# A change to a kernel

A Trainium2 kernel in raw Bass. Each change is traced through the code before it is run; then its result is given, and at the end why.

## The inputs

From the reference program:

~~~python
kernel_name = 'mk_perceiver_d1_seqx_r4_9ce5fa'
~~~

The reference program's inputs, by name, type and shape:

~~~text
x: float32 [2, 256, 256]
ctx_1024: float32 [2, 4096, 256]
L0_xattn_Wq: float32 [256, 1024]
L0_xattn_bq: float32 [1024]
L0_xattn_Wk: float32 [256, 1024]
L0_xattn_bk: float32 [1024]
L0_xattn_Wv: float32 [256, 1024]
L0_xattn_bv: float32 [1024]
L0_xattn_Wo: float32 [1024, 256]
L0_xattn_bo: float32 [256]
L0_attn_W_q: float32 [256, 256]
L0_attn_W_k: float32 [256, 256]
L0_attn_W_v: float32 [256, 256]
L0_attn_W_o: float32 [256, 256]
L0_attn_W_down_kv: float32 [256, 64]
L0_attn_W_up_k: float32 [64, 256]
L0_attn_W_up_v: float32 [64, 256]
L0_ffn_w_gate: float32 [704, 256]
L0_ffn_w_up: float32 [704, 256]
L0_ffn_w_down: float32 [256, 704]
~~~

## The kernel

This version passes the check below. Parts that the changes do not touch are left out, as marked.

~~~python
from contextlib import ExitStack
import concourse.bass as bass
from concourse import mybir
ALU = mybir.AluOpType
ACT = mybir.ActivationFunctionType
AX = mybir.AxisListType
F32 = mybir.dt.float32
F32R = mybir.dt.float32r
P = 128
def cross_attention(nc, x, ctx, Wq, bq, Wk, bk, Wv, bv, Wo, ident, y):
    B, S, D = x.shape
    CTX = ctx.shape[1]
    KT = D // P
    HD = 64
    H = Wq.shape[1] // HD
    QT = S // P
    CH = 1024
    NCH = CTX // CH
    PIECE = 512
    NP = CTX // PIECE
    PAIRS = H // 2
    STEPS = 2 * NCH
# ... lines 23 to 28 stand in the diff
    EPS = 1e-5
    assert STEPS == NP and TB * QT == 8
    with ExitStack() as st:
        def ps(name, shape):
            return st.enter_context(nc.psum_tensor(name, shape, F32))
        def tile(name, shape, dt=F32):
            return st.enter_context(nc.sbuf_tensor(name, shape, dt))
        def sem(name):
            return st.enter_context(nc.semaphore(name))
        psS = ps("psS", [P, QT, CH])
        psT = ps("psT", [P, 2, 512])
        psO = ps("psO", [P, 512])
# ... lines 41 to 67 stand in the diff
        negM = tile("negM", [P, 2 * QT])
        dif = tile("dif", [P, 2, QT, NCH])
        edif = tile("edif", [P, 2, QT, NCH])
        le = tile("le", [P, 2, QT, NCH])
        L = tile("L", [P, 2 * QT])
        rL = tile("rL", [P, 2 * QT])
        wts = tile("wts", [P, 2, QT, NCH])
        oweighed = tile("oweighed", [P, NCH, 2 * HD])
# ... lines 76 to 101 stand in the diff
            sem(n) for n in ("negM_ok", "dif_ok", "edif_ok", "le_ok", "L_ok", "rL_ok", "wts_ok"))
        post_ps, comb = sem("post_ps"), sem("comb")
        o2_ps, o2_ok, y_ps, y_ok = sem("o2_ps"), sem("o2_ok"), sem("y_ps"), sem("y_ok")
        def wait(eng, s, val):
            if isinstance(val, int) and val <= 0:
                return
            eng.wait_ge(s, val)
# ... lines 109 to 117 left out
        def piece_of(g, c, b, s):
            if s < NP - LEAD:
                return g, c, b, s + LEAD, True
            if isinstance(g, int) and c == PAIRS - 1:
                return g + 1, 0, b + 1, s + LEAD - NP, b + 1 < B
            return g + 1, c + 1, b, s + LEAD - NP, True
        def is_first(g):
# ... lines 125 to 134 stand in the diff
        def _(sp):
            sp.dma_start(y[:, :, :], x.rearrange("b (t p) d -> p (b t) d", p=P)).then_inc(s_x, 16)
            for n in range(3):
                sp.dma_start(staging[n], ctx_t[0, n]).then_inc(ctx_in[n], 16)
            def load_w(g, c):
                for k, (w, s, used) in enumerate(((Wk, raw_k, wk_ok), (Wv, raw_v, wv_ok), (Wq, raw_q, wq_ok))):
                    wait(sp, used, g * (4 if w is Wq else 2))
# ... lines 142 to 149 stand in the diff
            for half in range(2):
                sp.dma_start(bqT[half * HD:(half + 1) * HD, :], bq.rearrange("(h d) -> d h", d=HD), allow_slow_non_contiguous=True)\
                    .then_inc(s_bias, 16)
            for n in range(3, NP):
                sp.wait_ge(prep_ps, KT * (n - 2))
                sp.dma_start(staging[n % 3], ctx_t[0, n]).then_inc(ctx_in[n % 3], 16)
            def body(g, c, b):
# ... lines 157 to 159 left out
                if preps(g, b):
                    for n in range(NP):
                        sp.wait_ge(prep_ps, 2 * ((b + 1) * NP + n))
                        sp.dma_start(cst[:, :, :], ctx_t[b + 1, n]).then_inc(ctx_in[0], 16)
                wait(sp, y_ps, g)
                sp.dma_start(wo[:, :], Wo[bass.ds(c * P, P), :]).then_inc(wo_in, 16)
            pairs(sp, body)
# ... lines 167 to 173 stand in the diff
            def split_w(g, k, w_s, raw, done):
                wait(pool, raw, 16 * (g + 1))
                src = wraw[:, k, :, :]
                pool.tensor_copy(w_s[:, 0, :, :], src).then_inc(done, 1)
                wait(pool, done, 2 * g + 1)
                pool.tensor_tensor(w_s[:, 1, :, :], src, w_s[:, 0, :, :].bitcast(F32), ALU.subtract)\
                    .then_inc(done, 1)
                wait(pool, done, 2 * g + 2)
            def split_wq(g):
# ... lines 183 to 187 left out
                for twin in range(2):
                    pool.tensor_tensor(wq_s[:, 1, :, :, twin, :], src, wq_s[:, 0, :, :, 0, :].bitcast(F32),
                                       ALU.subtract).then_inc(wq_ok, 1)
                wait(pool, wq_ok, 4 * g + 4)
            def split_piece(m, slot):
                wait(pool, kraw_ok, m + 1)
                raw = kraw[:, slot % 2, :]
                pool.tensor_copy(khi[:, :], raw[:, :]).then_inc(khi_ok, 1)
                wait(pool, khi_ok, m + 1)
# ... lines 197 to 205 stand in the diff
            split_w(0, 1, wv_s, raw_v, wv_ok)
            split_wq(0)
            for m in range(LEAD):
                split_piece(m, m)
            def body(g, c, b):
                for s in range(STEPS):
                    n = g * STEPS + s
                    pg, _, _, slot, some = piece_of(g, c, b, s)
                    if s == NP - LEAD - 1 and not is_last(g):
                        wait(pool, vt_ps, n + LEAD + 1)
                        split_w(g + 1, 1, wv_s, raw_v, wv_ok)
                        wait(pool, k_ps, n + LEAD + 1)
                        split_w(g + 1, 0, wk_s, raw_k, wk_ok)
                    if s == NP - LEAD + 1 and not is_last(g):
                        wait(pool, q_ps, g + 1)
# ... lines 221 to 225 left out
        def _(pe):
            mm = pe.matmul
            def scores(n, s, qt, g):
                c, h = s // 2, s % 2
                if qt == 0:
                    if h == 0:
                        wait(pe, k_split, 4 * (n + 2))
                    if s == 0:
                        wait(pe, q_ok, 2 * (g + 1))
                wait(pe, exp_ok, 2 * (n - 1) + qt + 1)
# ... lines 236 to 243 stand in the diff
                    wait(pe, exp_ok, 2 * n + 2)
                wait(pe, pl_ok, 4 * n + t - 1)
# ... lines 246 to 252 stand in the diff
                wait(pe, pl_ok, 4 * n + t + 1)
                if t == 0:
                    wait(pe, oc_ok, n)
                if h == 0:
# ... lines 257 to 263 stand in the diff
                last.then_inc(av_ok, 1)
            def project(w_s, w_ok, pg, slot, done):
                if slot == 0:
                    wait(pe, w_ok, 2 * pg + 2)
                for i, (a, x_) in enumerate(((0, ctxT_hi), (1, ctxT_hi), (0, ctxT_lo))):
                    for kt in range(KT):
                        last = mm(psW[:, :], w_s[:, a, kt, :], x_[:, kt, slot * PIECE:(slot + 1) * PIECE],
                                  start=(i == 0 and kt == 0), stop=(i == 2 and kt == KT - 1))
                last.then_inc(done, 1)
            def turn_v():
                for k in range(KPP):
                    last = pe.transpose(psW[:, k * P:(k + 1) * P], vraw[:, k * P:(k + 1) * P], ident[:, :])
                last.then_inc(v_ps, 1)
            def project_q(g, b):
                wait(pe, wq_ok, 4 * g + 4)
                for h in range(2):
                    for i, (a, x_) in enumerate(((0, xnT_hi), (1, xnT_hi), (0, xnT_lo))):
                        for kt in range(KT):
                            last = mm(psW[:, h * S:(h + 1) * S],
                                      wq_s[:, a, kt, h, :, :].rearrange("p a d -> p (a d)"),
                                      x_[:, kt, b * S:(b + 1) * S],
                                      start=(i == 0 and kt == 0), stop=(i == 2 and kt == KT - 1))
                last.then_inc(q_ps, 1)
            def turn_ctx(arrived, count, src, kt, dst):
                wait(pe, arrived, count)
                for k in range(KPP):
                    last = pe.transpose(dst[:, k * P:(k + 1) * P], src[:, k, kt * P:(kt + 1) * P], ident[:, :])
# ... lines 291 to 297 stand in the diff
                    last = pe.transpose(psW[:, qt * P:(qt + 1) * P], on[:, qt, :], ident[:, :])
                last.then_inc(o2_ps, 1)
            def project_o(g):
                wait(pe, wo_in, 16 * (g + 1))
                for qt in range(QT):
                    last = mm(psW[:, qt * D:(qt + 1) * D], o2T[:, qt * P:(qt + 1) * P], wo[:, :],
                              start=True, stop=True)
                last.then_inc(y_ps, 1)
            pe.wait_ge(ident_ok, 1)
            for kt in range(KT):
                pe.wait_ge(xn_ok, B * QT)
# ... lines 309 to 311 left out
            for n in range(NP):
                for kt in range(KT):
                    i = KT * n + kt
                    if i == 2:
                        pe.wait_ge(xnT_l, KT)
                    wait(pe, prep_l, i - len(prep_banks) + 1)
                    turn_ctx(ctx_in[n % 3], 16 * (n // 3 + 1), staging[n % 3], kt, prep_banks[i % len(prep_banks)])
            pe.wait_ge(xnT_l, KT)
# ... lines 320 to 326 stand in the diff
                project(wk_s, wk_ok, 0, m, k_ps)
                pe.wait_ge(kraw_ok, m + 1)
                turn_v()
            pe.wait_ge(prep_l, 2 * NP)
            for qt in range(QT):
                scores(0, 0, qt, 0)
            def body(g, c, b):
                for s in range(STEPS):
                    n = g * STEPS + s
                    pg, _, _, slot, some = piece_of(g, c, b, s)
                    last_step = is_last(g) and s == STEPS - 1
                    if not last_step:
                        for qt in range(QT):
                            scores(n + 1, (s + 1) % STEPS, qt, g + 1 if s == STEPS - 1 else g)
                    turn(n, 0)
# ... lines 342 to 356 stand in the diff
                        project(wv_s, wv_ok, pg, slot, vt_ps)
                    turn(n, 2)
                    values(n, s, 0)
# ... lines 360 to 408 stand in the diff
                            turn_ctx(ctx_in[0], 16 * (3 + s + 1), cst, kt, psW)
            pairs(pe, body)
            wait(pe, oc_ok, N)
            wait(pe, y_ok, GP - 1)
            wait(pe, v_lo, N)
            for k, (h, qt) in enumerate(((0, 0), (0, 1), (1, 0), (1, 1))):
                wait(pe, comb, 8 * (GP - 1) + 2 * k - 1 if k else 0)
                post(GP - 1, h, qt)
            pe.wait_ge(comb, 8 * GP)
            turn_o(GP - 1)
            pe.wait_ge(o2_ok, GP)
            project_o(GP - 1)
        @block.scalar
        def _(act):
            def split_hi(dst, src, done):
                act.activation(dst, src, ACT.Copy).then_inc(done, 1)
            def exp(n, s, qt, g):
# ... lines 426 to 455 stand in the diff
            def p_hi(n, t):
                wait(act, t_ok, 4 * n + t + 1)
                wait(act, av_ok, 4 * n + t - TB + 1)
# ... lines 459 to 476 stand in the diff
                v_hi_(m, m)
            for qt in range(QT):
                exp(0, 0, qt, 0)
            def body(g, c, b):
                for s in range(STEPS):
                    n = g * STEPS + s
                    pg, _, _, slot, some = piece_of(g, c, b, s)
# ... lines 484 to 513 stand in the diff
                            prep_hi((b + 1) * NP + s, kt, s, psW[:, :])
            pairs(act, body)
            o2(GP - 1)
        @block.vector
        def _(dve):
            def maximum(n, s, qt, g):
                c, h = s // 2, s % 2
                wait(dve, s_ok, 2 * n + qt + 1)
                dve.tensor_reduce(negm[:, h, qt, c:c + 1], psS[:, qt, :], AX.X, ALU.max, negate=True)\
                   .then_inc(max_ok, 1)
            def p_lo(n, t):
                wait(dve, ph_ok, 4 * n + t + 1)
                dve.tensor_tensor(pT_lo[:, t, :], psT[:, t % 2, :], pT_hi[:, t, :].bitcast(F32), ALU.subtract)\
# ... lines 527 to 541 stand in the diff
                dve.tensor_tensor(ctxT_lo[:, kt, keys], src, ctxT_hi[:, kt, keys].bitcast(F32), ALU.subtract)\
                   .then_inc(prep_l, 1)
            def weigh(g):
                v4 = lambda a: a[:, :, :, :].rearrange("p h q c -> p (h q) c")
                wide = lambda a: a[:, :].unsqueeze(2).to_broadcast([P, 2 * QT, NCH])
                wait(dve, max_ok, 2 * STEPS * (g + 1))
                dve.tensor_reduce(negM[:, :], v4(negm), AX.X, ALU.min).then_inc(negM_ok, 1)
                wait(dve, negM_ok, g + 1)
                dve.tensor_tensor(v4(dif), wide(negM), v4(negm), ALU.subtract).then_inc(dif_ok, 1)
            def weigh_end(g):
# ... lines 552 to 554 left out
                wait(dve, exp_ok, 2 * STEPS * (g + 1))
                dve.tensor_tensor(v4(le), v4(edif), v4(lsum), ALU.mult).then_inc(le_ok, 1)
                wait(dve, le_ok, g + 1)
                dve.tensor_reduce(L[:, :], v4(le), AX.X, ALU.add).then_inc(L_ok, 1)
                wait(dve, L_ok, g + 1)
# ... lines 560 to 577 stand in the diff
            def add_y(g, b):
                wait(dve, y_ps, g + 1)
# ... lines 580 to 590 stand in the diff
                dve.bn_stats(bnst[:, :], y[:, r, :]).then_inc(ln_step, 1)
                wait(dve, ln_step, 2 * r + 1)
                dve.bn_aggr(mv[:, r, :], bnst[:, :]).then_inc(ln_step, 1)
            dve.wait_ge(sd_ok, 1)
            dve.reciprocal(sd[:, :], sd[:, :]).then_inc(sd_ok, 1)
            dve.wait_ge(sd_ok, 2)
            for r in range(B * QT):
                dve.tensor_scalar(xn[:, r, :], y[:, r, :], mv[:, r, 0:1], sd[:, r:r + 1], ALU.subtract, ALU.mult)\
                   .then_inc(xn_ok, 1)
            for kt in range(KT):
# ... lines 601 to 611 stand in the diff
            split_q(0)
            for m in range(LEAD):
                v_lo_(m, m)
            for qt in range(QT):
                maximum(0, 0, qt, 0)
            def body(g, c, b):
                for s in range(STEPS):
                    n = g * STEPS + s
                    _, _, _, slot, some = piece_of(g, c, b, s)
                    more = not (is_last(g) and s == STEPS - 1)
                    if s == STEPS - 1:
                        weigh(g)
                    if more:
                        if s == STEPS - 1:
                            wait(dve, dif_ok, g + 1)
                        maximum(n + 1, (s + 1) % STEPS, 0, g)
                    if s == STEPS - 1:
                        weigh_end(g)
                    p_lo(n, 0)
                    p_lo(n, 1)
# ... lines 632 to 658 stand in the diff
    D = W_q.shape[0]
    KT = D // P
    R = y.shape[1]
    QT = 2
    B = R // QT
    S = QT * P
    H = 16
    HD = D // H
# ... lines 667 to 669 left out
    EPS = 1e-5
    U = B * H
# ... lines 672 to 683 left out
    with ExitStack() as st:
        def ps(name, shape):
            return st.enter_context(nc.psum_tensor(name, shape, F32))
        def tile(name, shape, dt=F32):
            return st.enter_context(nc.sbuf_tensor(name, shape, dt))
        def sem(name):
            return st.enter_context(nc.semaphore(name))
        psP = ps("saP", [P, 2, 512])
        psS = ps("saS", [P, 2, QT, S])
        psT = ps("saT", [P, 2, KT, S])
        psO = ps("saO", [P, B, QT, D])
# ... lines 695 to 698 left out
        xn = tile("sa_xn", [P, R, D])
# ... lines 700 to 702 left out
        kT = tile("sa_kT", [P, KT, R * P])
# ... lines 704 to 711 left out
        negm = tile("sa_negm", [P, U, QT])
# ... lines 713 to 717 left out
        oT = tile("sa_oT", [P, KT, R * P])
        bnst = tile("sa_bn", [P, 6])
        mv = tile("sa_mv", [P, R, 2])
        sd = tile("sa_sd", [P, R])
        epst = tile("sa_eps", [P, 1])
# ... lines 723 to 745 left out
        wg_in, wu_in, wd_in, zero_ok = sem("ff_wg"), sem("ff_wu"), sem("ff_wd"), sem("ff_zero")
        wq, wt_ps, wt_ok = sem("ff_wq"), sem("ff_wt_ps"), sem("ff_wt_ok")
        fstat_ok, fsd_ok, fxn_ok = sem("ff_stat"), sem("ff_sdok"), sem("ff_xnok")
        chain, xq_ok, hq_ok = sem("ff_chain"), sem("ff_xq"), sem("ff_hq")
        xt_ps, xt_ok = sem("ff_xt_ps"), sem("ff_xt_ok")
        gu_ps, eg_ok, gu_free = sem("ff_gu"), sem("ff_eg"), sem("ff_gufree")
        hT_ps, hT_ok, d_ps, res_ok, stored = (sem(n) for n in ("ff_hTps", "ff_hTok", "ff_dps", "ff_res", "ff_out"))
        w_in = [sem(f"sa_w{i}") for i in range(7)]
        bo_in = sem("sa_bo_in")
        const, masks = sem("sa_const"), sem("sa_masks")
        x1_ok, stat_ok, sd_ok, xn_ok = sem("sa_x1"), sem("sa_stat"), sem("sa_sdok"), sem("sa_xnok")
        decay_a, decay_ok = sem("sa_decay_a"), sem("sa_decay_ok")
        proj_ps, proj_ok = sem("sa_proj_ps"), sem("sa_proj_ok")
        qm_ok = sem("sa_qm_ok")
        s_ok, sd_done, max_ok, exp_ok = sem("sa_s_ok"), sem("sa_sd"), sem("sa_max"), sem("sa_exp")
        t_ok, pT_ok, av_ok = sem("sa_t"), sem("sa_pTok"), sem("sa_av")
        rl_ok, on_ok, out_ps, out_ok = sem("sa_rlok"), sem("sa_on"), sem("sa_out_ps"), sem("sa_out")
        plan = [("x", 0), ("x", 1), ("kv", 0), ("kv", 1), ("q", 0), ("q", 1), ("lat", 0),
                ("k", 0), ("k", 1), ("v", 0), ("v", 1)]
        at = {key: n for n, key in enumerate(plan)}
# ... lines 766 to 778 left out
        def _(sp):
            sp.dma_start(bot[:, :], bo.rearrange("(o n) -> o n", o=1).to_broadcast([P, D])).then_inc(bo_in, 16)
# ... lines 781 to 800 left out
        def _(pool):
            pool.memset(win[:, :, FT - 1, :], 0.0).then_inc(zero_ok, 1)
            pool.memset(epst[:, :], EPS).then_inc(const, 1)
# ... lines 804 to 807 left out
            pool.affine_select(out=hm[:, :], in_=hm[:, :], compare_op=ALU.is_ge, fill=0.0, base=0,
                               pattern=[[-HD, HPT]], channel_multiplier=1).then_inc(masks, 1)
            pool.wait_ge(masks, 1)
            pool.affine_select(out=hm[:, :], in_=hm[:, :], compare_op=ALU.is_ge, fill=0.0, base=HD - 1,
                               pattern=[[HD, HPT]], channel_multiplier=-1).then_inc(masks, 1)
        @block.tensor
        def _(pe):
            mm = pe.matmul
# ... lines 816 to 845 left out
            pe.wait_ge(proj_ok, at[("x", 1)] + 1)
# ... lines 847 to 854 left out
            pe.wait_ge(proj_ok, at[("kv", 1)] + 1)
# ... lines 856 to 858 left out
            pe.wait_ge(proj_ok, at[("lat", 0)] + 1)
# ... lines 860 to 863 left out
            def scores(u):
                b, h = u // H, u % H
                if u == 0:
                    pe.wait_ge(proj_ok, at[("k", 1)] + 1)
# ... lines 868 to 875 left out
                last.then_inc(s_ok, 1)
            def turn(u):
# ... lines 878 to 884 left out
                last.then_inc(t_ok, 1)
            def values(u):
                b, h = u // H, u % H
                if u == 0:
                    pe.wait_ge(proj_ok, len(plan))
                pe.wait_ge(pT_ok, u + 1)
                for qt in range(QT):
                    for kt in range(KT):
                        last = mm(psO[:, b, qt, h * HD:(h + 1) * HD], pT[:, u % 2, kt, qt * P:(qt + 1) * P],
                                  vr[:, b * KT + kt, h * HD:(h + 1) * HD], start=(kt == 0), stop=(kt == KT - 1))
                last.then_inc(av_ok, 1)
# ... lines 896 to 986 left out
        def _(act):
            act.wait_ge(stat_ok, 2 * R)
            act.wait_ge(const, 1)
            act.activation(sd[:, :], mv[:, :, 1], ACT.Sqrt, bias=epst[:, 0:1]).then_inc(sd_ok, 1)
# ... lines 991 to 993 left out
            act.activation(rel[:, :, :], relf[:, :, :], ACT.Exp, scale=-DECAY).then_inc(decay_a, 1)
            def copy_out(key, dst, width=512, rows=P):
                n = at[key]
                act.wait_ge(proj_ps, n + 1)
                act.activation(dst, psP[0:rows, n % 2, 0:width], ACT.Copy).then_inc(proj_ok, 1)
# ... lines 999 to 1009 left out
            def weight_out(n):
# ... lines 1011 to 1018 left out
                elif n % 2 == 0:
                    act.activation(wdT[:, 0:FH, (c - 4) * P:(c - 3) * P],
                                   src[:, 0:FH * P].rearrange("p (j d) -> p j d", j=FH), ACT.Copy).then_inc(wt_ok, 1)
                else:
                    act.activation(wdT[:, FH:FT - 1, (c - 4) * P:(c - 3) * P],
                                   src[:, 0:(FH - 1) * P].rearrange("p (j d) -> p j d", j=FH - 1), ACT.Copy)
                    act.activation(wdT[0:LASTF, FT - 1, (c - 4) * P:(c - 3) * P],
                                   src[0:LASTF, (FH - 1) * P:FH * P], ACT.Copy).then_inc(wt_ok, 1)
            for u in range(U + 2):
                if turns_at(u) is not None:
                    weight_out(turns_at(u))
                if u < U:
                    b, h = u // H, u % H
                    act.wait_ge(max_ok, u + 1)
                    if u >= 2:
                        act.wait_ge(t_ok, u - 1)
                    for qt in range(QT):
                        act.activation(pr[:, u % 2, qt, :], sd_[:, u % 2, qt, :], ACT.Exp,
                                       bias=negm[:, u, qt:qt + 1], accum_out=lsum[:, b, qt, h:h + 1])\
                           .then_inc(exp_ok, 1)
                if u >= 2:
                    n = u - 2
                    act.wait_ge(t_ok, n + 1)
                    if n >= 2:
                        act.wait_ge(av_ok, n - 1)
                    act.activation(pT[:, n % 2, :, :], psT[:, n % 2, :, :], ACT.Copy).then_inc(pT_ok, 1)
            for kt in range(KT):
                act.wait_ge(out_ps, kt + 1)
                act.activation(oT[:, kt, :], psP[:, kt, :], ACT.Copy).then_inc(out_ok, 1)
            for half in range(2):
                act.wait_ge(fstat_ok, 4 * half + 4)
                act.activation(sd[:, 2 * half:2 * half + 2], mv[:, 2 * half:2 * half + 2, 1], ACT.Sqrt,
                               bias=epst[:, 0:1]).then_inc(fsd_ok, 1)
            act.wait_ge(fsd_ok, 2)
            act.activation(spare[:, :], epst[:, :], ACT.Silu)
            for half in range(2):
                act.wait_ge(xt_ps, half + 1)
                act.activation(xqT[:, :, 2 * half * P:(2 * half + 2) * P],
                               psX[:, half, :].rearrange("p (k c) -> p k c", k=KT), ACT.Copy).then_inc(xt_ok, 1)
            for r in range(R + 1):
# ... lines 1059 to 1063 left out
                if r >= 1:
                    n = r - 1
                    for half in range(2):
# ... lines 1067 to 1069 left out
                        if half == 0:
                            act.activation(hT[:, n % 2, 0:FH, :].rearrange("p a b -> p (a b)"), psX[:, 0, 0:FH * P],
                                           ACT.Copy).then_inc(hT_ok, 1)
                        else:
                            act.activation(hT[:, n % 2, FH:FT - 1, :].rearrange("p a b -> p (a b)"),
                                           psX[:, 1, 0:(FH - 1) * P], ACT.Copy)
                            act.activation(hT[0:LASTF, n % 2, FT - 1, :], psX[0:LASTF, 1, (FH - 1) * P:FH * P],
                                           ACT.Copy).then_inc(hT_ok, 1)
        @block.vector
        def _(dve):
            dve.wait_ge(bo_in, 16)
            for r in range(R):
                dve.tensor_tensor(y[:, r, :], y[:, r, :], bot[:, :], ALU.add).then_inc(x1_ok, 1)
            for r in range(R):
# ... lines 1084 to 1088 left out
                dve.bn_aggr(mv[:, r, :], bnst[:, :]).then_inc(stat_ok, 1)
            dve.wait_ge(sd_ok, 1)
            dve.reciprocal(sd[:, :], sd[:, :]).then_inc(sd_ok, 1)
            dve.wait_ge(sd_ok, 2)
# ... lines 1093 to 1096 left out
            dve.tensor_scalar(decay[:, :, :], rel[:, :, :], float(D) ** -0.5, None, ALU.mult).then_inc(decay_ok, 1)
            dve.wait_ge(masks, 2)
            for h in range(H):
                dve.wait_ge(proj_ok, at[("q", h // HPT)] + 1)
# ... lines 1101 to 1163 left out
            for half in range(2):
                dve.wait_ge(out_ps, KT + half + 1)
                rows = y[:, 2 * half:2 * half + 2, :]
# ... lines 1167 to 1219 left out
def perceiver_layer(nc, x, ctx, xWq, xbq, xWk, xbk, xWv, xbv, xWo, xbo, W_q, W_k, W_v, W_o, W_down_kv, W_up_k,
                    W_up_v, w_gate, w_up, w_down, out):
    B, S, D = x.shape
    with nc.sbuf_tensor("ident", [P, P], F32) as ident, nc.sbuf_tensor("y", [P, B * S // P, D], F32) as y:
# ... lines 1224 to 1245 left out
~~~

## The check

Each version is built for the chip and then run in the instruction-level simulator with its race detector on. The run must end, and the outputs must be finite and agree with the reference within bounds. A version can fail by a data race, a semaphore race, a deadlock, NaN or inf, wrong values, a read of memory that it has not written, or a refusal by the build. The simulator fills memory that was never written with NaN and refuses most reads of bytes that still belong to an earlier tile. The race detector takes semaphore waits and drains, with what follows from them, as order. Queue order serves between TensorE's matmuls and transposes, except in the row-tile case below; on another engine it does not order a compute instruction's write after an earlier compute instruction's read, whatever the distance. It also counts as data races, when nothing orders them, two engines on one PSUM bank and 32-partition quadrant, reads included; two matmuls from different row tiles of one tiling mode into one bank and quadrant; and two Pool instructions in which different Q7 cores both read or both write the same 16 partitions, the cores being counted from each operand's start partition. A wait on an engine's compute instruction covers its earlier compute instructions. Most reads of SBUF or PSUM bytes last written under another tensor's name are refused, padding included.

## Change 1, to the kernel above

~~~diff
--- before.py
+++ after.py
@@ -23,6 +23,9 @@
     GP = B * PAIRS
     N = GP * STEPS
     LEAD = 4
+    KRING = 3
+    VRING = 6
+    ORING = 5
     KPP = PIECE // P
     TB = CH // (2 * P)
     SCALE = float(HD) ** -0.5
@@ -41,27 +44,26 @@
         psW = ps("psW", [P, 512])
         ctxT_hi = tile("ctxT_hi", [P, KT, CTX], F32R)
         ctxT_lo = tile("ctxT_lo", [P, KT, CTX], F32R)
-        kT = tile("kT", [P, NCH, 2, 2, PIECE], F32R)
+        kT = tile("kT", [P, KRING, 2, 2, PIECE], F32R)
         khi = tile("khi", [P, PIECE], F32R)
-        v = tile("v", [P, NP, KPP, 2, 2, HD], F32R)
+        v = tile("v", [P, VRING, KPP, 2, 2, HD], F32R)
         kraw = tile("kraw", [P, 2, PIECE])
         vraw = tile("vraw", [P, PIECE])
-        prob = tile("prob", [P, QT, CH])
+        prob = tile("prob", [P, 2, QT, CH])
         pT_hi = tile("pT_hi", [P, TB, 512], F32R)
         pT_lo = tile("pT_lo", [P, TB, 512], F32R)
-        oT = tile("oT", [P, 2, NCH, S])
+        oT = tile("oT", [P, 2, ORING, S])
         wraw = tile("wraw", [P, 3, KT, P])
         wo = tile("wo", [P, D])
         wk_s = tile("wk_s", [P, 2, KT, P], F32R)
         wv_s = tile("wv_s", [P, 2, KT, P], F32R)
         wq_s = tile("wq_s", [P, 2, KT, 2, 2, HD], F32R)
-        qraw = tile("qraw", [P, 2, S])
-        q_hi = tile("q_hi", [P, 2, S], F32R)
-        q_lo = tile("q_lo", [P, 2, S], F32R)
+        q_hi = tile("q_hi", [P, 2, 2, S], F32R)
+        q_lo = tile("q_lo", [P, 2, 2, S], F32R)
         xnT_hi = tile("xnT_hi", [P, KT, B * S], F32R)
         xnT_lo = tile("xnT_lo", [P, KT, B * S], F32R)
         cst = tile("cst", [P, KPP, D])
-        staging = [cst[:, :, :], oT[:, 0, :, :], oT[:, 1, :, :]]
+        staging = [cst[:, :, :], oT[:, 0, 0:KPP, :], oT[:, 1, 0:KPP, :]]
         prep_banks = [psT[:, 0, :], psT[:, 1, :]] + [psS[:, a, b:b + 512] for a in range(QT) for b in (0, 512)]
         negm = tile("negm", [P, 2, QT, NCH])
         lsum = tile("lsum", [P, 2, QT, NCH])
@@ -76,26 +78,25 @@
         on = tile("on", [P, QT, 2 * HD])
         o2T = tile("o2T", [P, S])
         biases = tile("biases", [P, PAIRS, 4])
-        bias = tile("bias", [P, 4])
         bqT = tile("bqT", [P, H])
         bnst = tile("bnst", [P, 6])
         mv = tile("mv", [P, B * QT, 2])
         sd = tile("sd", [P, B * QT])
         epst = tile("epst", [P, 1])
-        xn = prob[:, :, :].rearrange("p a (b d) -> p (a b) d", d=D)[:, 0:B * QT, :]
+        xn = prob[:, 0, :, :].rearrange("p a (b d) -> p (a b) d", d=D)[:, 0:B * QT, :]
         s_x, s_bias, s_bo = sem("s_x"), sem("s_bias"), sem("s_bo")
         ctx_in = [sem(f"ctx_in{i}") for i in range(3)]
         khi_ok = sem("khi_ok")
         raw_k, raw_v, raw_q, wo_in = sem("raw_k"), sem("raw_v"), sem("raw_q"), sem("wo_in")
         ident_ok, const_ok = sem("ident_ok"), sem("const_ok")
         ln_step, sd_ok, xn_ok, xnT_ps, xnT_h, xnT_l = (sem(f"ln{i}") for i in range(6))
-        bq8_ok, bias_ok = sem("bq8_ok"), sem("bias_ok")
+        bq8_ok = sem("bq8_ok")
         prep_ps, prep_h, prep_l = sem("prep_ps"), sem("prep_h"), sem("prep_l")
         k_ps, v_ps, kraw_ok, k_split = sem("k_ps"), sem("v_ps"), sem("kraw_ok"), sem("k_split")
         vt_ps, vraw_ok = sem("vt_ps"), sem("vraw_ok")
         v_hi, v_lo = sem("v_hi"), sem("v_lo")
         wk_ok, wv_ok, wq_ok = sem("wk_ok"), sem("wv_ok"), sem("wq_ok")
-        q_ps, qraw_ok, q_ok = sem("q_ps"), sem("qraw_ok"), sem("q_ok")
+        q_ps, qh_ok, q_ok = sem("q_ps"), sem("qh_ok"), sem("q_ok")
         s_ok, max_ok, exp_ok = sem("s_ok"), sem("max_ok"), sem("exp_ok")
         t_ok, ph_ok, pl_ok, av_ok, oc_ok = (sem(n) for n in ("t_ok", "ph_ok", "pl_ok", "av_ok", "oc_ok"))
         negM_ok, dif_ok, edif_ok, le_ok, L_ok, rL_ok, wts_ok = (
@@ -125,10 +126,14 @@
             return isinstance(g, int) and g == 0
         def is_last(g):
             return isinstance(g, int) and g == GP - 1
+        def key_slot(m):
+            return (m // 2) % KRING
+        def out_slot(g, c):
+            return (NCH * g + c) % ORING
         def preps(g, b):
             return isinstance(g, int) and g % PAIRS == PAIRS - 1 and b + 1 < B
         def prep_at_x1(g, b, s):
-            return preps(g, b) and s not in (0, 1, STEPS - 2)
+            return preps(g, b) and s not in (0, 1, 2, 3, STEPS - 2)
         ctx_t = ctx.rearrange("b (n t p) d -> b n p t d", t=KPP, p=P)
         block = st.enter_context(nc.Block())
         @block.sync
@@ -142,8 +147,7 @@
                     sp.dma_start(wraw[:, k, :, :], w.rearrange("(t p) n -> p t n", p=P)[:, :, bass.ds(c * P, P)])\
                         .then_inc(s, 16)
             load_w(0, 0)
-            bias_loads = ((biases[:, :, 0], bk), (biases[:, 1:PAIRS, 1], bv[0:(PAIRS - 1) * P]),
-                          (biases[:, 0:1, 1], bv[(PAIRS - 1) * P:PAIRS * P]))
+            bias_loads = ((biases[:, :, 0], bk), (biases[:, :, 1], bv))
             for dst, src in bias_loads:
                 sp.dma_start(dst, src.rearrange("(a p) -> p a", p=P), allow_slow_non_contiguous=True)\
                     .then_inc(s_bias, 16)
@@ -167,7 +171,7 @@
         @block.gpsimd
         def _(pool):
             pool.memset(ident[:, :], 0.0).then_inc(const_ok, 1)
-            pool.memset(epst[:, :], EPS).then_inc(const_ok, 1)
+            pool.memset(epst[:, :], EPS / SCALE ** 2).then_inc(const_ok, 1)
             pool.wait_ge(const_ok, 2)
             pool.affine_select(out=ident[:, :], in_=ident[:, :], compare_op=ALU.not_equal, fill=1.0, base=0,
                                pattern=[[-1, P]], channel_multiplier=1).then_inc(ident_ok, 1)
@@ -197,9 +201,9 @@
                 half = slice(HD * (slot % 2), HD * (slot % 2) + HD)
                 for h in range(2):
                     own = slice(HD * h, HD * h + HD)
-                    pool.tensor_copy(kT[half, slot // 2, h, 0, :], raw[own, :])\
+                    pool.tensor_copy(kT[half, key_slot(m), h, 0, :], raw[own, :])\
                         .then_inc(k_split, 1)
-                    pool.tensor_tensor(kT[half, slot // 2, h, 1, :], raw[own, :], khi[own, :].bitcast(F32),
+                    pool.tensor_tensor(kT[half, key_slot(m), h, 1, :], raw[own, :], khi[own, :].bitcast(F32),
                                        ALU.subtract).then_inc(k_split, 1)
                 wait(pool, k_split, 4 * m + 4)
             split_w(0, 0, wk_s, raw_k, wk_ok)
@@ -236,8 +240,9 @@
                 for i, (q, part) in enumerate(((q_hi, 0), (q_lo, 0), (q_hi, 1))):
                     for half in range(2):
                         rows = slice(HD * half, HD * half + HD)
-                        last = mm(psS[:, qt, half * PIECE:(half + 1) * PIECE], q[rows, h, qt * P:(qt + 1) * P],
-                                  kT[rows, c, h, part, :], start=(i == 0), stop=(i == 2))
+                        last = mm(psS[:, qt, half * PIECE:(half + 1) * PIECE],
+                                  q[rows, g % 2, h, qt * P:(qt + 1) * P],
+                                  kT[rows, key_slot(STEPS * g + 2 * c), h, part, :], start=(i == 0), stop=(i == 2))
                 last.then_inc(s_ok, 1)
             def turn(n, t):
                 if t == 0:
@@ -246,7 +251,7 @@
                 for k in range(2):
                     for qt in range(QT):
                         last = pe.transpose(psT[:, t % 2, k * S + qt * P:k * S + qt * P + P],
-                                            prob[:, qt, (2 * t + k) * P:(2 * t + k + 1) * P], ident[:, :])
+                                            prob[:, n % 2, qt, (2 * t + k) * P:(2 * t + k + 1) * P], ident[:, :])
                 last.then_inc(t_ok, 1)
             def values(n, s, t):
                 c, h = s // 2, s % 2
@@ -257,7 +262,7 @@
                     wait(pe, v_lo, n + t // 2 + 1)
                 for k in range(2):
                     kt = 2 * t + k
-                    w = v[:, 2 * c + kt // KPP, kt % KPP, h, :, :].rearrange("p a d -> p (a d)")
+                    w = v[:, (n - n % 2 + kt // KPP) % VRING, kt % KPP, h, :, :].rearrange("p a d -> p (a d)")
                     mm(psO[:, 0:S], w, pT_hi[:, t, k * S:(k + 1) * S], start=(kt == 0), stop=False)
                     last = mm(psO[:, 0:S], w, pT_lo[:, t, k * S:(k + 1) * S], start=False,
                               stop=(kt == 2 * TB - 1))
@@ -291,7 +296,8 @@
                 last.then_inc(prep_ps, 1)
             def post(g, h, qt):
                 for c in range(NCH):
-                    last = pe.transpose(psW[:, c * P:(c + 1) * P], oT[:, h, c, qt * P:(qt + 1) * P], ident[:, :])
+                    last = pe.transpose(psW[:, c * P:(c + 1) * P], oT[:, h, out_slot(g, c), qt * P:(qt + 1) * P],
+                                        ident[:, :])
                 last.then_inc(post_ps, 1)
             def turn_o(g):
                 for qt in range(QT):
@@ -320,7 +326,7 @@
             project_q(0, 0)
             for m in range(LEAD):
                 wait(pe, prep_l, 2 * m + 2)
-                wait(pe, qraw_ok, 2)
+                wait(pe, q_ok, 2)
                 wait(pe, v_lo, m)
                 project(wv_s, wv_ok, 0, m, vt_ps)
                 pe.wait_ge(vraw_ok, m + 1)
@@ -342,15 +348,11 @@
                     turn(n, 1)
                     if preps(g, b) and s > 0:
                         wait(pe, prep_l, 2 * ((b + 1) * NP + s))
-                    elif b > 0 and isinstance(g, int) and c == 0 and s == 0:
+                    elif b > 0 and c == 0 and s == 0:
                         wait(pe, prep_l, 2 * (b + 1) * NP)
-                    elif s == 1 and not is_first(g):
-                        wait(pe, comb, 8 * (g - 1) + 3)
-                    elif s == 2 and not is_first(g):
-                        wait(pe, comb, 8 * (g - 1) + 7)
-                    elif s == 3 and not is_first(g):
+                    elif s == 5 and not is_first(g):
                         wait(pe, o2_ok, g)
-                    elif s == 4 and not is_first(g):
+                    elif s == 6 and not is_first(g):
                         wait(pe, y_ok, g)
                     if some:
                         wait(pe, v_lo, n + LEAD)
@@ -360,49 +362,42 @@
                     if some:
                         wait(pe, vraw_ok, n + LEAD + 1)
                         project(wk_s, wk_ok, pg, slot, k_ps)
-                    if s in (0, 1) and not is_first(g):
-                        wait(pe, oc_ok, (g - 1) * STEPS + 7 + s)
-                        wait(pe, kraw_ok, n + LEAD + 1)
-                        post(g - 1, s, 0)
-                    if s == STEPS - 2 and not is_last(g):
-                        wait(pe, kraw_ok, n + LEAD + 1)
-                        project_q(g + 1, b + 1 if preps(g, b) else b)
-                    if prep_at_x1(g, b, s):
-                        wait(pe, kraw_ok, n + LEAD + 1)
-                        turn_ctx(ctx_in[0], 16 * (3 + s + 1), cst, 0, psW)
                     turn(n, 3)
                     values(n, s, 1)
                     if some:
-                        if s in (0, 1) and not is_first(g):
-                            wait(pe, comb, 8 * (g - 1) + 4 * s + 1)
+                        wait(pe, kraw_ok, n + LEAD + 1)
+                    if s < 4 and not is_first(g):
+                        wait(pe, oc_ok, (g - 1) * STEPS + 7 + s // 2)
+                        post(g - 1, s // QT, s % QT)
+                    elif s == STEPS - 2 and not is_last(g):
+                        project_q(g + 1, b + 1 if preps(g, b) else b)
+                    elif prep_at_x1(g, b, s):
+                        turn_ctx(ctx_in[0], 16 * (3 + s + 1), cst, 0, psW)
+                    values(n, s, 2)
+                    if some:
+                        if s < 4 and not is_first(g):
+                            wait(pe, comb, 8 * (g - 1) + 2 * s + 1)
                         elif s == STEPS - 2:
-                            wait(pe, qraw_ok, 2 * (g + 2))
+                            wait(pe, q_ok, 2 * (g + 2))
                         elif prep_at_x1(g, b, s):
                             wait(pe, prep_l, 2 * ((b + 1) * NP + s) + 1)
+                        turn_v()
+                    values(n, s, 3)
+                    if s in (4, 5) and not is_first(g):
+                        wait(pe, v_lo, n + LEAD + 1)
+                        if s == 4:
+                            wait(pe, comb, 8 * g)
+                            turn_o(g - 1)
                         else:
-                            wait(pe, kraw_ok, n + LEAD + 1)
-                        turn_v()
-                    values(n, s, 2)
-                    values(n, s, 3)
-                    if s < 4 and not is_first(g):
-                        wait(pe, v_lo, n + LEAD + 1)
-                    if s in (0, 1) and not is_first(g):
-                        post(g - 1, s, 1)
-                    elif s == 2 and not is_first(g):
-                        wait(pe, comb, 8 * g)
-                        turn_o(g - 1)
-                    elif s == 3 and not is_first(g):
-                        wait(pe, o2_ok, g)
-                        project_o(g - 1)
+                            wait(pe, o2_ok, g)
+                            project_o(g - 1)
                     if preps(g, b):
                         for kt in range(1 if prep_at_x1(g, b, s) else 0, KT):
                             if kt and not prep_at_x1(g, b, s):
                                 wait(pe, prep_l, 2 * ((b + 1) * NP + s) + 1)
-                            elif s in (0, 1):
-                                wait(pe, comb, 8 * (g - 1) + 4 * s + 3)
-                            elif s == 2:
+                            elif s == 4:
                                 wait(pe, o2_ok, g)
-                            elif s == 3:
+                            elif s == 5:
                                 wait(pe, y_ok, g)
                             else:
                                 wait(pe, v_lo, n + LEAD + 1)
@@ -426,30 +421,28 @@
                 c, h = s // 2, s % 2
                 wait(act, max_ok, 2 * n + qt + 1)
                 if qt == 0:
-                    wait(act, t_ok, 4 * n)
+                    wait(act, t_ok, 4 * (n - 1))
                 if s == 0 and qt == 0:
                     wait(act, le_ok, g)
-                act.activation(prob[:, qt, :], psS[:, qt, :], ACT.Exp, bias=negm[:, h, qt, c:c + 1],
+                act.activation(prob[:, n % 2, qt, :], psS[:, qt, :], ACT.Exp, bias=negm[:, h, qt, c:c + 1],
                                accum_out=lsum[:, h, qt, c:c + 1]).then_inc(exp_ok, 1)
             def raw_k_(m, pg, slot):
-                if slot == 0:
-                    wait(act, bias_ok, pg + 1)
                 wait(act, k_ps, m + 1)
                 wait(act, k_split, 4 * (m - 1))
-                act.activation(kraw[:, slot % 2, :], psW[:, :], ACT.Identity, bias=bias[:, 0:1])\
+                act.activation(kraw[:, slot % 2, :], psW[:, :], ACT.Identity,
+                               bias=biases[:, pg % PAIRS, 0:1])\
                    .then_inc(kraw_ok, 1)
             def v_raw(m):
                 wait(act, vt_ps, m + 1)
                 act.activation(vraw[:, :], psW[:, :], ACT.Copy).then_inc(vraw_ok, 1)
             def v_hi_(m, slot):
                 wait(act, v_ps, m + 1)
-                split_hi(v[:, slot, :, :, 0, :], psW[:, :].rearrange("p (k h d) -> p k h d", k=KPP, h=2), v_hi)
-            def q_raw(g):
-                wait(act, bias_ok, g + 1)
+                split_hi(v[:, m % VRING, :, :, 0, :], psW[:, :].rearrange("p (k h d) -> p k h d", k=KPP, h=2), v_hi)
+            def q_high(g):
                 wait(act, q_ps, g + 1)
                 for h in range(2):
-                    act.activation(qraw[:, h, :], psW[:, h * S:(h + 1) * S], ACT.Identity, scale=SCALE,
-                                   bias=bias[:, 2 + h:3 + h]).then_inc(qraw_ok, 1)
+                    act.activation(q_hi[:, g % 2, h, :], psW[:, h * S:(h + 1) * S], ACT.Identity,
+                                   bias=biases[:, g % PAIRS, 2 + h:3 + h]).then_inc(qh_ok, 1)
             def prep_hi(count, kt, piece, src):
                 wait(act, prep_ps, 2 * count + kt + 1)
                 split_hi(ctxT_hi[:, kt, piece * PIECE:(piece + 1) * PIECE], src, prep_h)
@@ -459,18 +452,19 @@
                 split_hi(pT_hi[:, t, :], psT[:, t % 2, :], ph_ok)
             def o2(g):
                 wait(act, o2_ps, g + 1)
-                act.activation(o2T[:, :], psW[:, 0:S], ACT.Identity, bias=bias[:, 1:2])\
+                act.activation(o2T[:, :], psW[:, 0:S], ACT.Identity, bias=biases[:, g % PAIRS, 1:2])\
                    .then_inc(o2_ok, 1)
             act.wait_ge(ln_step, 2 * B * QT)
             act.wait_ge(const_ok, 2)
-            act.activation(sd[:, :], mv[:, :, 1], ACT.Sqrt, bias=epst[:, 0:1]).then_inc(sd_ok, 1)
+            act.activation(sd[:, :], mv[:, :, 1], ACT.Sqrt, scale=SCALE ** -2, bias=epst[:, 0:1]).then_inc(sd_ok, 1)
             for kt in range(KT):
                 act.wait_ge(xnT_ps, kt + 1)
                 split_hi(xnT_hi[:, kt, :], psS[:, kt, 0:B * S], xnT_h)
             for n in range(NP):
                 for kt in range(KT):
                     prep_hi(n, kt, n, prep_banks[(KT * n + kt) % len(prep_banks)])
-            q_raw(0)
+            act.wait_ge(bq8_ok, 1)
+            q_high(0)
             for m in range(LEAD):
                 v_raw(m)
                 raw_k_(m, 0, m)
@@ -484,30 +478,31 @@
                     if s == STEPS - 1:
                         wait(act, dif_ok, g + 1)
                         act.activation(edif[:, :, :, :], dif[:, :, :, :], ACT.Exp).then_inc(edif_ok, 1)
+                    more = not (is_last(g) and s == STEPS - 1)
+                    after = (n + 1, (s + 1) % STEPS)
                     p_hi(n, 0)
                     p_hi(n, 1)
                     if some:
                         v_raw(n + LEAD)
                     p_hi(n, 2)
+                    if more:
+                        exp(*after, 0, g + 1 if s == STEPS - 1 else g)
                     if some:
                         raw_k_(n + LEAD, pg, slot)
+                    p_hi(n, 3)
                     if s == STEPS - 2 and not is_last(g):
-                        q_raw(g + 1)
+                        q_high(g + 1)
                     if prep_at_x1(g, b, s):
                         prep_hi((b + 1) * NP + s, 0, s, psW[:, :])
-                    p_hi(n, 3)
+                    if more:
+                        exp(*after, 1, g + 1 if s == STEPS - 1 else g)
                     if some:
                         v_hi_(n + LEAD, slot)
-                    if not (is_last(g) and s == STEPS - 1):
-                        for qt in range(QT):
-                            exp(n + 1, (s + 1) % STEPS, qt, g + 1 if s == STEPS - 1 else g)
                     wait(act, av_ok, 4 * n + 4)
-                    if s == 0:
-                        wait(act, post_ps, 4 * g - 2)
-                    if s == 1:
-                        wait(act, post_ps, 4 * g)
-                    act.activation(oT[:, s % 2, s // 2, :], psO[:, 0:S], ACT.Copy).then_inc(oc_ok, 1)
-                    if s == 2 and not is_first(g):
+                    if s in (2, 3):
+                        wait(act, post_ps, 4 * (g - 1) + 2 * (s - 1))
+                    act.activation(oT[:, s % 2, out_slot(g, s // 2), :], psO[:, 0:S], ACT.Copy).then_inc(oc_ok, 1)
+                    if s == 4 and not is_first(g):
                         o2(g - 1)
                     if preps(g, b):
                         for kt in range(1 if prep_at_x1(g, b, s) else 0, KT):
@@ -527,15 +522,15 @@
                    .then_inc(pl_ok, 1)
             def v_lo_(m, slot):
                 wait(dve, v_hi, m + 1)
-                dve.tensor_tensor(v[:, slot, :, :, 1, :], psW[:, :].rearrange("p (k h d) -> p k h d", k=KPP, h=2),
-                                  v[:, slot, :, :, 0, :].bitcast(F32), ALU.subtract).then_inc(v_lo, 1)
+                at = m % VRING
+                dve.tensor_tensor(v[:, at, :, :, 1, :], psW[:, :].rearrange("p (k h d) -> p k h d", k=KPP, h=2),
+                                  v[:, at, :, :, 0, :].bitcast(F32), ALU.subtract).then_inc(v_lo, 1)
             def split_q(g):
-                wait(dve, qraw_ok, 2 * g + 2)
-                wait(dve, s_ok, 2 * STEPS * g)
-                dve.tensor_copy(q_hi[:, :, :], qraw[:, :, :]).then_inc(q_ok, 1)
-                wait(dve, q_ok, 2 * g + 1)
-                dve.tensor_tensor(q_lo[:, :, :], qraw[:, :, :], q_hi[:, :, :].bitcast(F32), ALU.subtract)\
-                   .then_inc(q_ok, 1)
+                for h in range(2):
+                    wait(dve, qh_ok, 2 * g + h + 1)
+                    dve.scalar_tensor_tensor(q_lo[:, g % 2, h, :], psW[:, h * S:(h + 1) * S],
+                                             biases[:, g % PAIRS, 2 + h:3 + h], q_hi[:, g % 2, h, :].bitcast(F32),
+                                             ALU.add, ALU.subtract).then_inc(q_ok, 1)
             def prep_lo(count, kt, piece, src):
                 wait(dve, prep_h, 2 * count + kt + 1)
                 keys = slice(piece * PIECE, (piece + 1) * PIECE)
@@ -560,18 +555,20 @@
                 dve.reciprocal(rL[:, :], L[:, :]).then_inc(rL_ok, 1)
                 wait(dve, rL_ok, g + 1)
                 dve.tensor_tensor(v4(wts), v4(edif), wide(rL), ALU.mult).then_inc(wts_ok, 1)
-            def combine(g, k):
+            def weigh_out(g, k):
                 h, qt = k // QT, k % QT
-                base = 8 * g + 2 * k
                 wait(dve, post_ps, 4 * g + k + 1)
                 if k == 0:
                     wait(dve, wts_ok, g + 1)
-                    wait(dve, o2_ps, g)
-                wait(dve, comb, base)
+                wait(dve, comb, 8 * g + 2 * k)
                 dve.tensor_tensor(oweighed[:, :, :], psW[:, :].rearrange("p (c d) -> p c d", c=NCH),
                                   wts[:, h, qt, :].unsqueeze(2).to_broadcast([P, NCH, 2 * HD]), ALU.mult)\
                    .then_inc(comb, 1)
-                wait(dve, comb, base + 1)
+            def add_out(g, k):
+                h, qt = k // QT, k % QT
+                if k == 0:
+                    wait(dve, o2_ps, g)
+                wait(dve, comb, 8 * g + 2 * k + 1)
                 dve.tensor_reduce(on[:, qt, h * HD:(h + 1) * HD],
                                   oweighed[:, :, :].rearrange("p c (a d) -> p d (c a)", a=2), AX.X, ALU.add)\
                    .then_inc(comb, 1)
@@ -580,11 +577,6 @@
                 wait(dve, y_ok, g)
                 rows = y[:, b * QT:(b + 1) * QT, :].rearrange("p q d -> p (q d)")
                 dve.tensor_tensor(rows, psW[:, :], rows, ALU.add).then_inc(y_ok, 1)
-            def take_bias(g, c):
-                wait(dve, kraw_ok, STEPS * g)
-                wait(dve, o2_ok, g - 1)
-                dve.tensor_scalar(bias[:, :].unsqueeze(1), biases[:, bass.ds(c, 1), :], 1.0, None, ALU.mult)\
-                   .then_inc(bias_ok, 1)
             dve.wait_ge(s_x, 16)
             for r in range(B * QT):
                 wait(dve, ln_step, 2 * r)
@@ -601,11 +593,10 @@
                 dve.wait_ge(xnT_h, kt + 1)
                 dve.tensor_tensor(xnT_lo[:, kt, :], psS[:, kt, 0:B * S], xnT_hi[:, kt, :].bitcast(F32),
                                   ALU.subtract).then_inc(xnT_l, 1)
-            dve.wait_ge(s_bias, 16 * 5)
+            dve.wait_ge(s_bias, 16 * 4)
             dve.tensor_scalar(biases[:, :, 2:4], bqT[:, :].rearrange("p (a h) -> p a h", h=2), SCALE, None,
                               ALU.mult).then_inc(bq8_ok, 1)
             dve.wait_ge(bq8_ok, 1)
-            take_bias(0, 0)
             for n in range(NP):
                 for kt in range(KT):
                     prep_lo(n, kt, n, prep_banks[(KT * n + kt) % len(prep_banks)])
@@ -632,27 +623,26 @@
                     if more:
                         maximum(n + 1, (s + 1) % STEPS, 1, g)
                     p_lo(n, 2)
-                    if s in (0, 1) and not is_first(g):
-                        combine(g - 1, 2 * s)
+                    if s < 4 and not is_first(g):
+                        weigh_out(g - 1, s)
+                    p_lo(n, 3)
+                    if s < 4 and not is_first(g):
+                        add_out(g - 1, s)
                     if s == STEPS - 2 and not is_last(g):
                         split_q(g + 1)
                     if prep_at_x1(g, b, s):
                         prep_lo((b + 1) * NP + s, 0, s, psW[:, :])
-                    p_lo(n, 3)
                     if some:
                         v_lo_(n + LEAD, slot)
-                    if s in (0, 1) and not is_first(g):
-                        combine(g - 1, 2 * s + 1)
-                    if s == 3 and not is_first(g):
-                        add_y(g - 1, b - 1 if isinstance(g, int) and c == 0 else b)
-                    if s == NP - LEAD - 1:
-                        take_bias(g + 1, piece_of(g, c, b, NP - 1)[1])
+                    if s == 5 and not is_first(g):
+                        add_y(g - 1, b - 1 if c == 0 else b)
                     if preps(g, b):
                         for kt in range(1 if prep_at_x1(g, b, s) else 0, KT):
                             prep_lo((b + 1) * NP + s, kt, s, psW[:, :])
             pairs(dve, body)
             for k in range(2 * QT):
-                combine(GP - 1, k)
+                weigh_out(GP - 1, k)
+                add_out(GP - 1, k)
             add_y(GP - 1, B - 1)
 def self_attention_and_ffn(nc, W_q, W_k, W_v, W_o, W_down_kv, W_up_k, W_up_v, bo, w_gate, w_up, w_down, ident, y,
                            out):
~~~

### Trace

1. The diff, in order.
 - Constants KRING=3, VRING=6, ORING=5.
 - kT, v and oT become rings. prob and q_hi/q_lo gain a parity dimension. qraw and `bias` go. staging and xn are re-sliced.
 - Semaphores bias_ok and qraw_ok go; qh_ok comes.
 - key_slot and out_slot are new. prep_at_x1 excludes s=2,3 as well.
 - The bv load becomes one DMA (s_bias 5→4 transfers). epst is scaled to match the Sqrt scale.
 - Pool writes kT by key_slot.
 - PE: scores, turn, values and post are re-indexed. The psW uses move: post to s<4, turn_o to s=4, project_o to s=5.
 - ACT: exp(n+1) moves inside the step, q_high reads psW, and the oT waits change.
 - DVE: split_q reads psW directly, combine is split in two, take_bias goes.

 Shapes from the printed lines: S=256 and QT=2; psW is [P,512] fp32, one bank. post fills c*P for NCH=4, so STEPS=NP=8.

2. kT ring. At step n Pool writes piece n+4 into pair slot ((n+4)//2)%3. For n=6 that is pair 5, slot 2, which held pair 2, scored at steps 4 and 5. split_piece waits `kraw_ok, m + 1`, which follows k_ps n+5, and PE issued scores(n+1) before that projection. The overwrite is ordered.

3. v ring. At step n ACT writes piece n+4 into (n+4)%6, the slot of piece n-2. For n=6 that is piece 4, last used at step 5. ACT ended step 5 with `wait(act, av_ok, 4 * n + 4)`, which closes it. DVE's low part follows v_hi.

4. oT ring. For g=1, s=0,1 write slot 4, which pair 0 (slots 0..3) does not use. s=2 writes slot 0 of head 0 after `post_ps` ≥ 2, the two head-0 posts. s=3 writes slot 0 of head 1 after post_ps ≥ 4. The post of step 3 needs oc_ok 8, already met, so no cycle arises there. staging uses 4 of the 5 slots, before step 0 writes any.

5. prob. exp(n+1) writes parity (n+1)%2 after `t_ok` ≥ 4n, so turn(n-1) has finished. Scores reuse psS[qt] only after exp(n,qt). At g's last step exp of the next pair waits le_ok g+1. weigh_end needs exp_ok 16(g+1), given one step earlier on ACT, so the move makes no cycle.

6. Query path. Do ACT and DVE meet on psW? project_q fills psW[:, 0:256] and psW[:, 256:512], all in one 2 KiB bank. ACT then runs two activations with no wait between them:
 `act.activation(q_hi[:, g % 2, h, :], psW[:, h * S:(h + 1) * S], ... ).then_inc(qh_ok, 1)` for h=0, 1.
 DVE runs `wait(dve, qh_ok, 2 * g + h + 1)` and then a scalar_tensor_tensor reading psW[:, h*S:(h+1)*S].
 For g=0: ACT h=0 completes and qh_ok=1. DVE's h=0 read of psW may start. ACT's h=1 read of the same psW bank, over all 128 partitions, is the next ACT instruction and only gives qh_ok=2.

7. Does another line order ACT h=1 with DVE h=0? ACT before q_high waits `bq8_ok, 1`, and it waits q_ps 1 inside; neither concerns split_q. DVE's h=0 read increments q_ok, and ACT's h=1 does not wait on q_ok. DVE waits only qh_ok ≥ 1, which covers ACT's h=0 and earlier, not h=1. The pair is unordered. The Trainium skill's PSUM page says ScalarE-read with VectorE-read on one bank and quadrant raises a collision even on disjoint columns. The check counts reads too. The former code had DVE read qraw in SBUF, after both activations (`qraw_ok, 2 * g + 2`), so this exposure is new. It is met in the prologue, and again at each s=6 with g not last.

8. Operands of that instruction: one PSUM tensor, one SBUF tensor q_hi, and an SBUF pointer scalar. The one-PSUM-input limit holds. The value is (q·w + b) − q_hi, the right low part. Dropping SCALE from q is matched by SCALE² inside the variance root: rstd becomes SCALE·rstd, and bqT is still multiplied by SCALE.

9. psW reuse on PE. turn_v at s<4 waits `comb, 8 * (g - 1) + 2 * s + 1`, the matching weigh_out. s=5 waits o2_ok and s=6 waits y_ok. On preparing pairs the prep_l wait covers them, because turn_ctx follows turn_o and project_o with those waits. In weigh_out and add_out, comb counts 8g+2k+1 and 8g+2k+2, eight per pair, as the consumers expect.

10. The last pair. PE runs `if s in (4, 5) and not is_first(g): wait(pe, v_lo, n + LEAD + 1)` with no test of `some`. At g=GP-1, s=4: n = 8GP−4, so the value is 8GP+1 = N+1. v_lo rises only in v_lo_: 4 times in the prologue and once per step with `some`. piece_of gives some=False for s≥4 there, since b+1<B is false. The total is 4+(N−4)=N, and the epilogue itself waits for N. The old code used s<4, at most N. PE would therefore stop for ever here, a second and certain fault, late in this block.

11. `pairs` is left out, so whether g is ever symbolic in the new modulo indices cannot be seen; nothing rests on it. Both faults arise with plain integers: the prologue calls use g=0, and is_last requires an int.

12. Ranking. The psW conflict between ACT's second q_high read and DVE's first split_q read arises at g=0, before any step, and no wait orders it on any schedule. The v_lo deadlock is equally certain but is met only in the last pair. The forecast is that the race detector reports a PSUM bank race on psW first; the hang would be reported instead only if races were judged after the run.

Verdict before the run: it fails with a data race (chance of passing: 2 in 100).

### Result

The version failed with a data race.

~~~text
PsumBankConflict: PSUM bank conflict (core 0): DVE READ(psW) and the earlier Activation READ(psW) both use PSUM bank 7, partitions 0-31, and nothing orders them: the earlier instruction is Activation instruction #21 and engine DVE is only synchronized with Activation instructions through #20.
Prior Instruction I-12558 : ACT Activation out=[dt.float32r@q_hi_set+256:[[1024, 128], [1, 256]]] in=[dt.float32@psW_set+256:[[512, 128], [1, 256]], dt.float32@biases_set+3:[[32, 128], [1, 1]], 1, 0] func=ActivationFunctionType.Identity  update:S[qh_ok]++1
Current Instruction I-16130 : DVE TensorScalarPtr wait:S[qh_ok]>=1 out=[dt.float32r@q_lo_set:[[1024, 128], [1, 256]]] in=[dt.float32@psW_set:[[512, 128], [1, 256]], dt.float32@biases_set+2:[[32, 128], [1, 1]], dt.float32@q_hi_set:[[1024, 128], [1, 256]]] op0=AluOpType.add reverse0=False op1=AluOpType.subtract reverse1=False apply_transpose=False is_tensor_scalar_addr=False is_scalar_tensor_tensor=True is_tensor_tensor_scan=False negate_second_output=False  update:S[q_ok]++1
~~~

## Trying a fix

Steps 6 and 7 found this: DVE's `S[qh_ok]>=1` covers Activation #20, whereas #21 still reads psW+256 in bank 7. Waiting for `2 * g + 2` covers both halves. Step 10's `v_lo` hang needs a reachable count too: N once `some` is false.

~~~diff
--- before.py
+++ after.py
@@ -385,5 +385,5 @@
                     values(n, s, 3)
                     if s in (4, 5) and not is_first(g):
-                        wait(pe, v_lo, n + LEAD + 1)
+                        wait(pe, v_lo, n + LEAD + 1 if some else N)
                         if s == 4:
                             wait(pe, comb, 8 * g)
@@ -528,5 +528,5 @@
             def split_q(g):
                 for h in range(2):
-                    wait(dve, qh_ok, 2 * g + h + 1)
+                    wait(dve, qh_ok, 2 * g + 2)
                     dve.scalar_tensor_tensor(q_lo[:, g % 2, h, :], psW[:, h * S:(h + 1) * S],
                                              biases[:, g % PAIRS, 2 + h:3 + h], q_hi[:, g % 2, h, :].bitcast(F32),
~~~

Both ACT reads of psW now end before DVE's first, and PE still holds psW until q_ok. ACT issues the two activations back to back, so no cycle arises. In the last pair, v_lo reaches N at s=3, which also protects `turn_o` from the last `v_lo_` read. No buffer grows. The remaining risk is another fault hidden behind these two, in the rings or the moved psW uses; their recounted waits look closed. Chance of passing: 86 in 100.

The patched version passed the check.

The pass confirms both hunks together; neither ran alone, so the `v_lo` hunk rests on the recount, and the patched version was not run on a chip. The second hunk cures the race. It gives up only the overlap of VectorE's h=0 read with ScalarE's h=1 read, which was the fault itself. In its place, with VectorE's wait left at `2 * g + h + 1`, making the second activation wait for `q_ok` at `2 * g + 1` would order the same pair from ScalarE's side. Together with the patched wait it would be a cycle.

## Why change 1 failed

The deciding rule is the check's: two engines on one PSUM bank and quadrant conflict where nothing orders them, reads included. Before the change VectorE split `qraw` from SBUF, after both activations.

The second rule: a wait must not ask for more than its semaphore's final total.

A chip would likely meet the fault too (not run): the Trainium skill's PSUM page measured ScalarE-read with VectorE-read as `PSUM_COLLISION`, mostly with wrong data.

The trace in hindsight. The cause is the one forecast, and steps 6 and 7 decided it.

Step 8 misnames one factor: the code puts `scale=SCALE ** -2` and `EPS / SCALE ** 2` inside the root, so the root is divided by SCALE and its reciprocal is SCALE·rstd, as that step concludes.

Step 10's recount of the second fault holds too. The failing run stopped before it could show that hang.

The result settles step 12's doubt about which fault is reported first. Step 11 left the body of `pairs` open. The race does not rest on it, since the prologue shows it; step 10's total takes it that `pairs` runs `body` once for each pair, with `g` an integer in the last.

To carry over. When a change moves a VectorE read from an SBUF copy to the PSUM bank that ScalarE is still evacuating in several instructions, check that every ScalarE access to that bank and 32-partition quadrant is ordered against the read, by the wait's count or by a wait on ScalarE's side, and not only the one for the same columns. When a wait moves to a later loop step, recount its value against the semaphore's final total.
